# Compact embedding layout with overlapping stationary reads, double-buffered picked ids, and one-hot building shared between the Vector and Scalar engines

A Trainium2 kernel in raw Bass, reviewed for correctness before it was run.

## The reference

~~~python
import numpy as np
import jax
import jax.numpy as jnp
def _softmax(x, axis=-1):
    return jax.nn.softmax(x, axis=axis)
def _gelu(x):
    return jax.nn.gelu(x, approximate=True)
def _silu(x):
    return jax.nn.silu(x)
def _sigmoid(x):
    return jax.nn.sigmoid(x)
def _layernorm(x, axis=-1, eps=1e-05):
    m = jnp.mean(x, axis=axis, keepdims=True)
    v = jnp.var(x, axis=axis, keepdims=True)
    return (x - m) / jnp.sqrt(v + eps)
def _scatter_add(tgt, idx, src, axis=0):
    return tgt.at[idx].add(src)
def _segment_sum(src, seg, n):
    return jax.ops.segment_sum(src, seg, n)
kernel_name = 'mk_dlrm_tower_d1_rec_r8_4334e6'
def setup_inputs(seed: int=0):
    np.random.seed(seed)
    _w = jnp.asarray
    def _rec_inputs():
        import jax
        import jax.numpy as jnp
        _tk = jax.random.key(seed)
        dense_ctx = jax.random.normal(jax.random.fold_in(_tk, 190), (512, 16), jnp.float32)
        ids = jnp.stack([jax.random.randint(jax.random.fold_in(_tk, 200 + f), (512,), 0, v, jnp.int32) for f, v in enumerate([125000, 12500, 12500, 1250, 12500, 1000, 12500, 1250, 1250, 12500, 1000, 12500, 1000, 1250, 12500, 1250, 1250, 1250, 1250, 12500, 1250, 1250, 1250, 1000, 1000, 1000, 1250])], axis=1)
        tbl_0 = 0.05 * jax.random.normal(jax.random.fold_in(_tk, 500 + 0), (125000, 128), jnp.float32)
        tbl_1 = 0.05 * jax.random.normal(jax.random.fold_in(_tk, 500 + 1), (12500, 128), jnp.float32)
        tbl_2 = 0.05 * jax.random.normal(jax.random.fold_in(_tk, 500 + 2), (12500, 128), jnp.float32)
        tbl_3 = 0.05 * jax.random.normal(jax.random.fold_in(_tk, 500 + 3), (1250, 128), jnp.float32)
        tbl_4 = 0.05 * jax.random.normal(jax.random.fold_in(_tk, 500 + 4), (12500, 128), jnp.float32)
        tbl_5 = 0.05 * jax.random.normal(jax.random.fold_in(_tk, 500 + 5), (1000, 128), jnp.float32)
        tbl_6 = 0.05 * jax.random.normal(jax.random.fold_in(_tk, 500 + 6), (12500, 128), jnp.float32)
        tbl_7 = 0.05 * jax.random.normal(jax.random.fold_in(_tk, 500 + 7), (1250, 128), jnp.float32)
        tbl_8 = 0.05 * jax.random.normal(jax.random.fold_in(_tk, 500 + 8), (1250, 128), jnp.float32)
        tbl_9 = 0.05 * jax.random.normal(jax.random.fold_in(_tk, 500 + 9), (12500, 128), jnp.float32)
        tbl_10 = 0.05 * jax.random.normal(jax.random.fold_in(_tk, 500 + 10), (1000, 128), jnp.float32)
        tbl_11 = 0.05 * jax.random.normal(jax.random.fold_in(_tk, 500 + 11), (12500, 128), jnp.float32)
        tbl_12 = 0.05 * jax.random.normal(jax.random.fold_in(_tk, 500 + 12), (1000, 128), jnp.float32)
        tbl_13 = 0.05 * jax.random.normal(jax.random.fold_in(_tk, 500 + 13), (1250, 128), jnp.float32)
        tbl_14 = 0.05 * jax.random.normal(jax.random.fold_in(_tk, 500 + 14), (12500, 128), jnp.float32)
        tbl_15 = 0.05 * jax.random.normal(jax.random.fold_in(_tk, 500 + 15), (1250, 128), jnp.float32)
        tbl_16 = 0.05 * jax.random.normal(jax.random.fold_in(_tk, 500 + 16), (1250, 128), jnp.float32)
        tbl_17 = 0.05 * jax.random.normal(jax.random.fold_in(_tk, 500 + 17), (1250, 128), jnp.float32)
        tbl_18 = 0.05 * jax.random.normal(jax.random.fold_in(_tk, 500 + 18), (1250, 128), jnp.float32)
        tbl_19 = 0.05 * jax.random.normal(jax.random.fold_in(_tk, 500 + 19), (12500, 128), jnp.float32)
        tbl_20 = 0.05 * jax.random.normal(jax.random.fold_in(_tk, 500 + 20), (1250, 128), jnp.float32)
        tbl_21 = 0.05 * jax.random.normal(jax.random.fold_in(_tk, 500 + 21), (1250, 128), jnp.float32)
        tbl_22 = 0.05 * jax.random.normal(jax.random.fold_in(_tk, 500 + 22), (1250, 128), jnp.float32)
        tbl_23 = 0.05 * jax.random.normal(jax.random.fold_in(_tk, 500 + 23), (1000, 128), jnp.float32)
        tbl_24 = 0.05 * jax.random.normal(jax.random.fold_in(_tk, 500 + 24), (1000, 128), jnp.float32)
        tbl_25 = 0.05 * jax.random.normal(jax.random.fold_in(_tk, 500 + 25), (1000, 128), jnp.float32)
        tbl_26 = 0.05 * jax.random.normal(jax.random.fold_in(_tk, 500 + 26), (1250, 128), jnp.float32)
        _rk = jax.random.fold_in(_tk, 7)
        W_top1 = 0.0521996 * jax.random.normal(jax.random.fold_in(_tk, 801), (367, 512), jnp.float32)
        W_top2 = 0.0441942 * jax.random.normal(jax.random.fold_in(_tk, 802), (512, 256), jnp.float32)
        W_top3 = 0.0625 * jax.random.normal(jax.random.fold_in(_tk, 803), (256, 1), jnp.float32)
        b_top1 = jnp.zeros((512,), jnp.float32)
        b_top2 = jnp.zeros((256,), jnp.float32)
        return (dense_ctx, ids, tbl_0, tbl_1, tbl_2, tbl_3, tbl_4, tbl_5, tbl_6, tbl_7, tbl_8, tbl_9, tbl_10, tbl_11, tbl_12, tbl_13, tbl_14, tbl_15, tbl_16, tbl_17, tbl_18, tbl_19, tbl_20, tbl_21, tbl_22, tbl_23, tbl_24, tbl_25, tbl_26, W_top1, b_top1, W_top2, b_top2, W_top3)
    dense_ctx, ids, tbl_0, tbl_1, tbl_2, tbl_3, tbl_4, tbl_5, tbl_6, tbl_7, tbl_8, tbl_9, tbl_10, tbl_11, tbl_12, tbl_13, tbl_14, tbl_15, tbl_16, tbl_17, tbl_18, tbl_19, tbl_20, tbl_21, tbl_22, tbl_23, tbl_24, tbl_25, tbl_26, W_top1, b_top1, W_top2, b_top2, W_top3 = _rec_inputs()
    def _L0_rec_setup():
        import jax, jax.numpy as jnp
        import numpy as np
        NUM_FEATURES = 27
        EMBED_DIM = 128
        BATCH = 4096
        key = jax.random.key(seed)
        inputs = jax.random.normal(key, (BATCH, NUM_FEATURES, EMBED_DIM), dtype=jnp.float32)
        return {'inputs': inputs}
    _L0_rec_all = _L0_rec_setup()
    _L0_rec_in = {k: v for k, v in _L0_rec_all.items() if k in ()}
    del _L0_rec_all
    return {'dense_ctx': dense_ctx, 'ids': ids, 'tbl_0': tbl_0, 'tbl_1': tbl_1, 'tbl_2': tbl_2, 'tbl_3': tbl_3, 'tbl_4': tbl_4, 'tbl_5': tbl_5, 'tbl_6': tbl_6, 'tbl_7': tbl_7, 'tbl_8': tbl_8, 'tbl_9': tbl_9, 'tbl_10': tbl_10, 'tbl_11': tbl_11, 'tbl_12': tbl_12, 'tbl_13': tbl_13, 'tbl_14': tbl_14, 'tbl_15': tbl_15, 'tbl_16': tbl_16, 'tbl_17': tbl_17, 'tbl_18': tbl_18, 'tbl_19': tbl_19, 'tbl_20': tbl_20, 'tbl_21': tbl_21, 'tbl_22': tbl_22, 'tbl_23': tbl_23, 'tbl_24': tbl_24, 'tbl_25': tbl_25, 'tbl_26': tbl_26, 'W_top1': W_top1, 'b_top1': b_top1, 'W_top2': W_top2, 'b_top2': b_top2, 'W_top3': W_top3}
def reference(dense_ctx, ids, tbl_0, tbl_1, tbl_2, tbl_3, tbl_4, tbl_5, tbl_6, tbl_7, tbl_8, tbl_9, tbl_10, tbl_11, tbl_12, tbl_13, tbl_14, tbl_15, tbl_16, tbl_17, tbl_18, tbl_19, tbl_20, tbl_21, tbl_22, tbl_23, tbl_24, tbl_25, tbl_26, W_top1, b_top1, W_top2, b_top2, W_top3):
    import jax
    import jax.numpy as jnp
    def _L0_rec_ref(inputs):
        import jax, jax.numpy as jnp
        import numpy as np
        NUM_FEATURES = 27
        EMBED_DIM = 128
        BATCH = 4096
        interactions = jnp.einsum('bnd,bmd->bnm', inputs, inputs)
        n = inputs.shape[1]
        i, j = jnp.triu_indices(n, k=1)
        return interactions[:, i, j]
    e = jnp.stack([tbl_0[ids[:, 0]], tbl_1[ids[:, 1]], tbl_2[ids[:, 2]], tbl_3[ids[:, 3]], tbl_4[ids[:, 4]], tbl_5[ids[:, 5]], tbl_6[ids[:, 6]], tbl_7[ids[:, 7]], tbl_8[ids[:, 8]], tbl_9[ids[:, 9]], tbl_10[ids[:, 10]], tbl_11[ids[:, 11]], tbl_12[ids[:, 12]], tbl_13[ids[:, 13]], tbl_14[ids[:, 14]], tbl_15[ids[:, 15]], tbl_16[ids[:, 16]], tbl_17[ids[:, 17]], tbl_18[ids[:, 18]], tbl_19[ids[:, 19]], tbl_20[ids[:, 20]], tbl_21[ids[:, 21]], tbl_22[ids[:, 22]], tbl_23[ids[:, 23]], tbl_24[ids[:, 24]], tbl_25[ids[:, 25]], tbl_26[ids[:, 26]]], axis=1)
    z = _L0_rec_ref(e)
    z = z.reshape(z.shape[0], -1)
    h = jnp.concatenate([z, dense_ctx], axis=1)
    h = jnp.maximum(h @ W_top1 + b_top1, 0.0)
    h = jnp.maximum(h @ W_top2 + b_top2, 0.0)
    y = h @ W_top3
    return y
_drawn_inputs = setup_inputs
def setup_inputs(seed=0):
    import zlib
    import numpy as np
    out = dict(_drawn_inputs(seed))
    spreads = {'b_top1': (0.0, 0.1), 'b_top2': (0.0, 0.1)}
    factors = {}
    for name, (base, spread) in spreads.items():
        noise = np.random.default_rng([zlib.crc32(name.encode()), seed]).standard_normal(out[name].shape)
        drawn = base * np.exp(spread * noise) if base else spread * noise
        out[name] = jnp.asarray(drawn.astype(out[name].dtype))
    for name, factor in factors.items():
        out[name] = (out[name] * factor).astype(out[name].dtype)
    return out
~~~

## The kernel before

This version passed the check below.

~~~python
import concourse.bass as bass
from concourse import mybir
from contextlib import ExitStack
def dlrm_tower(nc, dense_rows, ids, picked_ids, gathered_tables, picked_tables,
               w1_chunks, b1_cols, w2, b2_cols, w3_cols, out):
    fp32 = mybir.dt.float32
    bf16 = mybir.dt.bfloat16
    fp16 = mybir.dt.float16
    i32 = mybir.dt.int32
    ALU = mybir.AluOpType
    ACT = mybir.ActivationFunctionType
    P = 128
    B, FG = ids.shape
    FP = picked_ids.shape[0]
    F = FG + FP
    D = gathered_tables[0].shape[1]
    T = B // P
    S = 4
    G = P // S
    Q = 32
    QUADS = [list(range(f, min(f + 4, FG))) for f in range(0, FG, 4)]
    NQ = len(QUADS)
    GB = 4
    GU = 2 * GB
    U = G // GU
    J = F - 1
    W = (J - TAIL) // 2
    DN = dense_rows.shape[0]
    BLOCK_ROWS = [W * W, W * W, W * W, J * TAIL]
    ROWS = BLOCK_ROWS[:3] + [BLOCK_ROWS[3] + DN]
    NC = len(ROWS)
    N1 = w2.shape[0] // P
    N2 = w2.shape[1] // P
    ORDER = [0, 2, 1, 3]
    V = 125
    CH = [t.shape[0] // V for t in picked_tables]
    CM = max(CH)
    BUFS = 2
    ctx = ExitStack()
    with ctx:
        def sb(name, shape, dt=fp32):
            return ctx.enter_context(nc.sbuf_tensor(name, shape, dt))
        def pb(name, shape, dt=fp32):
            return ctx.enter_context(nc.psum_tensor(name, shape, dt))
        def sem(name):
            return ctx.enter_context(nc.semaphore(name))
        ids_sb = sb("ids_sb", [P, T, FG], i32)
        pick_ids = sb("pick_ids", [V, FP, B], i32)
        pick_half = sb("pick_half", [V, 2, B], fp16)
        row_int = sb("row_int", [V, 2, CM], i32)
        row_no = sb("row_no", [V, 2, CM])
        table = sb("table", [V, 2, CM, D])
        parts = sb("parts", [V, BUFS, 2, CM, D], mybir.dt.float32r)
        hot = sb("hot", [V, BUFS, CM, B], mybir.dt.float32r)
        ident = sb("ident", [P, P])
        rows = sb("rows", [P, 2, FG, D])
        ET = sb("ET", [P, T, G, S, Q])
        gram = sb("gram", [P, 2, J, G])
        zT = sb("zT", [P, T, NC, P])
        w1_sb = sb("w1_sb", [P, NC, N1 * P])
        w2_sb = sb("w2_sb", [P, N1, N2 * P])
        w3_sb = sb("w3_sb", [P, N2])
        b1_sb = sb("b1_sb", [P, N1])
        b2_sb = sb("b2_sb", [P, N2])
        h1 = sb("h1", [P, N1, P])
        h2 = sb("h2", [P, N2, P])
        y_sb = sb("y_sb", [1, B])
        psT = pb("psT", [P, 2, 4, P])
        psG = pb("psG", [P, 2, 2, 512])
        psH = pb("psH", [P, 2, 4, P])
        psY = psH[0:1, 0, 3, :]
        def h1_psum(t, n):
            return psG[:, n // 2, n % 2, 0:P] if t == T - 1 else psH[:, n // 2, n % 2, :]
        psP = psG[:, :, 0, :]
        blocks = nc.dram_tensor("pair_blocks", (T, 2, P, W * G), fp32, kind="Internal").ap()
        tail = nc.dram_tensor("pair_tail", (T, P, TAIL * G), fp32, kind="Internal").ap()
        ids_in = sem("ids_in")
        ident_zero = sem("ident_zero")
        ident_ready = sem("ident_ready")
        pad_zero = sem("pad_zero")
        gram_zero = sem("gram_zero")
        w1_in = sem("w1_in")
        w2_in = sem("w2_in")
        small_in = sem("small_in")
        dense_in = sem("dense_in")
        gathered = [[sem(f"gathered_{t}_{q}") for q in range(NQ)] for t in range(T)]
        pick_ids_in = [sem(f"pick_ids_in_{k}") for k in range(FP)]
        row_int_ready = sem("row_int_ready")
        row_no_ready = sem("row_no_ready")
        table_in = [sem(f"table_in_{k}") for k in range(FP)]
        half_ready = sem("half_ready")
        hot_ready = sem("hot_ready")
        high_ready = sem("high_ready")
        rest_ready = sem("rest_ready")
        middle_ready = sem("middle_ready")
        low_ready = sem("low_ready")
        filled = sem("filled")
        picked = sem("picked")
        picked_out = sem("picked_out")
        et_dve = sem("et_dve")
        et_act = sem("et_act")
        multiplied = sem("multiplied")
        gram_dve = sem("gram_dve")
        gram_act = sem("gram_act")
        blocks_out = [sem(f"blocks_out_{t}") for t in range(T)]
        tail_out = [sem(f"tail_out_{t}") for t in range(T)]
        chunk_in = [[sem(f"chunk_in_{t}_{c}") for c in range(NC)] for t in range(T)]
        l1_done = sem("l1_done")
        l2_done = sem("l2_done")
        l3_done = sem("l3_done")
        h1_dve = sem("h1_dve")
        h1_act = sem("h1_act")
        h2_dve = sem("h2_dve")
        h2_act = sem("h2_act")
        y_ready = sem("y_ready")
        out_done = sem("out_done")
        BY_DVE = [n >= NQ and n % 2 == 0 for n in range(T * NQ)]
        def wait_copied(eng, n):
            if sum(BY_DVE[:n]):
                eng.wait_ge(et_dve, sum(BY_DVE[:n]))
            if n - sum(BY_DVE[:n]):
                eng.wait_ge(et_act, n - sum(BY_DVE[:n]))
        def quad_views(n):
            fs = QUADS[n % NQ]
            return (ET[:, n // NQ, :, :, fs[0]:fs[-1] + 1],
                    psT[:, n % 2, 0:len(fs), :].rearrange("d f (s g) -> d g s f", s=S))
        def unit_views(m, s):
            t, u = divmod(m, U)
            src = psG[Q * s:Q * s + J, m % 2, :, 0:GB * S * J].rearrange(
                "i b (g c) -> i b g c", c=S * J)[:, :, :, J * s:J * (s + 1)]
            dst = gram[Q * s:Q * s + J, t % 2, :, GU * u:GU * (u + 1)].rearrange("i j (b g) -> i b g j", g=GB)
            return dst, src
        steps = []
        for t in range(T):
            for u in range(U):
                steps.append(("unit", U * t + u))
                if t < T - 1 and u >= 1:
                    steps.append(("quad", NQ * (t + 1) + u - 1))
            if t < T - 1:
                rest = [("quad", NQ * (t + 1) + q) for q in range(U - 1, NQ)]
                layers = [("layer1", t - 1), ("layer2", t - 1), ("layer3", t - 1)] if t >= 1 else []
                for x in range(max(len(rest), len(layers))):
                    steps += layers[x:x + 1] + rest[x:x + 1]
        steps += [("layer1", T - 2), ("layer2", T - 2), ("chunk", 0), ("chunk", 1), ("layer3", T - 2),
                  ("chunk", 2), ("chunk", 3), ("relu1", T - 1), ("layer2", T - 1), ("layer3", T - 1)]
        block = ctx.enter_context(nc.Block())
        @block.sync
        def _(sp):
            sp.dma_start(ids_sb[:, :, :], ids.rearrange("(t p) f -> p t f", p=P)).then_inc(ids_in, 16)
            for k in range(FP):
                if k >= 1:
                    sp.dma_start(pick_ids[:, k, :], picked_ids[k].partition_broadcast(V)).then_inc(pick_ids_in[k], 16)
                if k >= 2:
                    sp.wait_ge(low_ready, k - 1)
                sp.dma_start(table[:, k % 2, 0:CH[k], :],
                             picked_tables[k].rearrange("(p c) d -> p c d", c=CH[k])).then_inc(table_in[k], 16)
            sp.dma_start(w1_sb[:, :, :], w1_chunks).then_inc(w1_in, 16)
            sp.dma_start(zT[BLOCK_ROWS[3]:ROWS[3], :, 3, :],
                         dense_rows.rearrange("k (t p) -> k t p", p=P)).then_inc(dense_in, 16)
            sp.dma_start(w2_sb[:, :, :], w2.rearrange("(k p) n -> p k n", p=P)).then_inc(w2_in, 16)
            sp.dma_start(b1_sb[:, :], b1_cols).then_inc(small_in, 16)
            sp.dma_start(b2_sb[:, :], b2_cols).then_inc(small_in, 16)
            sp.dma_start(w3_sb[:, :], w3_cols).then_inc(small_in, 16)
            def read_rows(t, c, block, i0, ni, w):
                src = block.rearrange("(s i) (j g) -> s i j g", s=S, g=G)[:, i0:i0 + ni, :, :].rearrange(
                    "s i j g -> (i j) s g")
                sp.dma_start(zT[0:ni * w, t, c, :].rearrange("r (s g) -> r s g", s=S), src
                             ).then_inc(chunk_in[t][c], 16)
            for t in range(T):
                sp.wait_ge(gram_dve, U * (t + 1))
                sp.wait_ge(gram_act, U * (t + 1))
                sp.dma_start(blocks[t].rearrange("b p c -> p b c"),
                             gram[:, t % 2, 0:2 * W, :].rearrange("p (b j) g -> p b (j g)", b=2)
                             ).then_inc(blocks_out[t], 16)
                sp.dma_start(tail[t], gram[:, t % 2, 2 * W:J, :].rearrange("p j g -> p (j g)")
                             ).then_inc(tail_out[t], 16)
                sp.wait_ge(blocks_out[t], 16)
                read_rows(t, 0, blocks[t, 0], 0, W, W)
                read_rows(t, 1, blocks[t, 1], 0, W, W)
                read_rows(t, 2, blocks[t, 1], W, W, W)
                sp.wait_ge(tail_out[t], 16)
                read_rows(t, 3, tail[t], 0, J, TAIL)
            sp.wait_ge(y_ready, T)
            sp.dma_start(out.rearrange("b o -> o b"), y_sb[:, :]).then_inc(out_done, 16)
            sp.wait_ge(out_done, 16)
        @block.gpsimd
        def _(pool):
            pool.memset(ident[:, :], 0.0).then_inc(ident_zero, 1)
            pool.wait_ge(ident_zero, 1)
            pool.affine_select(out=ident[:, :], in_=ident[:, :], compare_op=ALU.not_equal, fill=1.0, base=0,
                               pattern=[[-1, P]], channel_multiplier=1).then_inc(ident_ready, 1)
            pool.iota(row_int[:, 0, :], pattern=[[1, CM]], base=0, channel_multiplier=min(CH)).then_inc(row_int_ready, 1)
            pool.iota(row_int[:, 1, :], pattern=[[1, CM]], base=0, channel_multiplier=max(CH)).then_inc(row_int_ready, 1)
            pool.wait_ge(ids_in, 16)
            for t in range(T):
                if t >= 2:
                    pool.wait_ge(filled, NQ * (t - 1))
                for q in range(NQ):
                    for f in QUADS[q]:
                        pool.indirect_dma_start(
                            out=rows[:, t % 2, f, :], out_offset=None, in_=gathered_tables[f],
                            in_offset=bass.IndirectOffsetOnAxis(ap=ids_sb[:, t, f:f + 1], axis=0),
                        ).then_inc(gathered[t][q], 16)
        @block.tensor
        def _(pe):
            def transposes(n):
                t, q = divmod(n, NQ)
                pe.wait_ge(gathered[t][q], 16 * len(QUADS[q]))
                if n >= 2:
                    wait_copied(pe, n - 1)
                for x, f in enumerate(QUADS[q]):
                    last = pe.transpose(psT[:, n % 2, x, :], rows[:, t % 2, f, :], ident[:, :])
                last.then_inc(filled, 1)
            def pick(k):
                if k >= 2:
                    pe.wait_ge(picked_out, k - 1)
                for x, ready in enumerate((high_ready, low_ready)):
                    pe.wait_ge(ready, k + 1)
                    for c in range(CH[k]):
                        if x == 0:
                            pe.wait_ge(hot_ready, sum(CH[:k]) + c + 1)
                        last = pe.matmul(psP[:, k % 2, :], parts[:, k % BUFS, x, c, :], hot[:, k % BUFS, c, :],
                                         start=x == 0 and c == 0, stop=x == 1 and c == CH[k] - 1)
                last.then_inc(picked, 1)
            def product_unit(m):
                t, u = divmod(m, U)
                if u == 0:
                    wait_copied(pe, NQ * (t + 1))
                if m == 0:
                    pe.wait_ge(picked_out, FP)
                if m >= 2:
                    pe.wait_ge(gram_dve, m - 1)
                    pe.wait_ge(gram_act, m - 1)
                for x in range(GU):
                    group = ET[:, t, GU * u + x, :, :]
                    stationary = group.rearrange("d s f -> d (s f)")[:, 0:Q * (S - 1) + J]
                    o = psG[0:Q * (S - 1) + J, m % 2, x // GB, S * J * (x % GB):S * J * (x % GB + 1)]
                    last = pe.matmul(o, stationary, group[:, :, 1:F], start=True, stop=True)
                last.then_inc(multiplied, 1)
            def layer1(t):
                for c in range(NC):
                    pe.wait_ge(chunk_in[t][c], 16)
                if t == 0:
                    pe.wait_ge(w1_in, 16)
                    pe.wait_ge(dense_in, 16)
                else:
                    pe.wait_ge(y_ready, t)
                    pe.wait_ge(h2_act, t)
                for n in range(N1):
                    for c in range(NC):
                        last = pe.matmul(psH[:, n // 2, n % 2, :], w1_sb[0:ROWS[c], c, P * n:P * (n + 1)],
                                         zT[0:ROWS[c], t, c, :], start=c == 0, stop=c == NC - 1)
                    if n % 2 == 1:
                        last.then_inc(l1_done, 1)
            def last_layer1(c):
                if c == 0:
                    pe.wait_ge(gram_dve, U * T)
                    pe.wait_ge(gram_act, U * T)
                pe.wait_ge(chunk_in[T - 1][c], 16)
                for n in ORDER:
                    last = pe.matmul(psG[:, n // 2, n % 2, 0:P], w1_sb[0:ROWS[c], c, P * n:P * (n + 1)],
                                     zT[0:ROWS[c], T - 1, c, :], start=c == 0, stop=c == NC - 1)
                    if c == NC - 1:
                        last.then_inc(l1_done, 1)
            def layer2(t):
                if t == 0:
                    pe.wait_ge(w2_in, 16)
                if t < T - 1:
                    pe.wait_ge(h1_dve, 2 * (t + 1))
                    pe.wait_ge(h1_act, 2 * (t + 1))
                for k in ORDER:
                    pe.wait_ge(h1_dve if k < 2 else h1_act, 2 * t + 1 + k % 2)
                    for n in range(N2):
                        last = pe.matmul(psH[:, n, 2, :], w2_sb[:, k, P * n:P * (n + 1)], h1[:, k, :],
                                         start=k == ORDER[0], stop=k == ORDER[-1])
                        if k == ORDER[-1]:
                            last.then_inc(l2_done, 1)
            def layer3(t):
                if t == 0:
                    pe.wait_ge(small_in, 48)
                pe.wait_ge(h2_dve, t + 1)
                pe.wait_ge(h2_act, t + 1)
                for k in range(N2):
                    last = pe.matmul(psY, w3_sb[:, k:k + 1], h2[:, k, :], start=k == 0, stop=k == N2 - 1)
                last.then_inc(l3_done, 1)
            pe.wait_ge(ident_ready, 1)
            for x in range(max(FP, NQ)):
                if x < FP:
                    pick(x)
                if x < NQ:
                    transposes(x)
            pe.wait_ge(pad_zero, T)
            for step, x in steps:
                if step == "unit":
                    product_unit(x)
                elif step == "quad":
                    transposes(x)
                elif step == "layer1":
                    layer1(x)
                elif step == "layer2":
                    layer2(x)
                elif step == "layer3":
                    layer3(x)
                elif step == "chunk":
                    last_layer1(x)
        @block.vector
        def _(dve):
            def quad_copy(n):
                if BY_DVE[n]:
                    dve.wait_ge(filled, n + 1)
                    dve.tensor_copy(*quad_views(n)).then_inc(et_dve, 1)
            def halve(k):
                dve.wait_ge(pick_ids_in[k], 16)
                dve.tensor_copy(pick_half[:, k % 2, :], pick_ids[:, k, :]).then_inc(half_ready, 1)
                dve.wait_ge(half_ready, k + 1)
            def make_hot(k, chunks):
                for c in chunks:
                    no = row_no[:, int(CH[k] != min(CH)), c:c + 1]
                    dve.tensor_scalar(hot[:, k % BUFS, c, :], pick_ids[:, k, :], no, None, ALU.is_equal
                                      ).then_inc(hot_ready, 1)
            def split_rest(k):
                pass
            def split_low(k):
                dve.wait_ge(high_ready, k + 1)
                dve.tensor_tensor(parts[:, k % BUFS, 1, 0:CH[k], :], table[:, k % 2, 0:CH[k], :],
                                  parts[:, k % BUFS, 0, 0:CH[k], :], ALU.subtract).then_inc(low_ready, 1)
            def unit_copies(m):
                if m // U >= 2:
                    dve.wait_ge(blocks_out[m // U - 2], 16)
                    dve.wait_ge(tail_out[m // U - 2], 16)
                dve.wait_ge(multiplied, m + 1)
                dve.tensor_copy(*unit_views(m, 0))
                dve.tensor_copy(*unit_views(m, 1)).then_inc(gram_dve, 1)
            def relu1(t):
                for n in range(2):
                    dve.wait_ge(l1_done, 2 * t + 1 + (2 * n if t == T - 1 else 0))
                    dve.tensor_scalar(h1[:, n, :], h1_psum(t, n), b1_sb[:, n:n + 1], 0.0, ALU.add, ALU.max
                                      ).then_inc(h1_dve, 1)
            def relu2(t):
                dve.wait_ge(l2_done, N2 * t + 1)
                dve.tensor_scalar(h2[:, 0, :], psH[:, 0, 2, :], b2_sb[:, 0:1], 0.0, ALU.add, ALU.max
                                  ).then_inc(h2_dve, 1)
            def take_y(t):
                dve.wait_ge(l3_done, t + 1)
                dve.tensor_copy(y_sb[:, P * t:P * (t + 1)], psY).then_inc(y_ready, 1)
            dve.memset(gram[:, :, :, :].rearrange("p b j g -> p (b j g)"), 0.0).then_inc(gram_zero, 1)
            dve.wait_ge(gram_zero, 1)
            dve.wait_ge(row_int_ready, 2)
            dve.tensor_copy(row_no[:, :, :], row_int[:, :, :]).then_inc(row_no_ready, 1)
            dve.wait_ge(row_no_ready, 1)
            for k in range(FP):
                halve(k)
                if k >= BUFS:
                    dve.wait_ge(picked, k - BUFS + 1)
                make_hot(k, range(CH[k] // 2))
                split_rest(k)
                make_hot(k, range(CH[k] // 2, CH[k]))
                split_low(k)
                if 1 <= k <= T:
                    dve.memset(ET[:, k - 1, :, :, F:Q].rearrange("d g s f -> d (g s) f"), 0.0).then_inc(pad_zero, 1)
            dve.wait_ge(small_in, 48)
            for step, x in steps:
                if step == "unit":
                    unit_copies(x)
                elif step == "quad":
                    quad_copy(x)
                elif step in ("layer1", "relu1"):
                    relu1(x)
                elif step == "layer2":
                    relu2(x)
                elif step == "layer3":
                    take_y(x)
        @block.scalar
        def _(act):
            def quad_copy(n):
                if not BY_DVE[n]:
                    act.wait_ge(filled, n + 1)
                    act.copy(*quad_views(n)).then_inc(et_act, 1)
            def pick_copy(k):
                act.wait_ge(picked, k + 1)
                act.copy(ET[:, :, :, :, FG + k], psP[:, k % 2, :].rearrange("d (t s g) -> d t g s", t=T, s=S)
                         ).then_inc(picked_out, 1)
            def split(k):
                whole = table[:, k % 2, 0:CH[k], :]
                act.wait_ge(table_in[k], 16)
                if k >= BUFS:
                    act.wait_ge(picked, k - BUFS + 1)
                act.copy(parts[:, k % BUFS, 0, 0:CH[k], :], whole).then_inc(high_ready, 1)
            def unit_copies(m):
                if m // U >= 2:
                    act.wait_ge(blocks_out[m // U - 2], 16)
                    act.wait_ge(tail_out[m // U - 2], 16)
                act.wait_ge(multiplied, m + 1)
                act.copy(*unit_views(m, 2))
                act.copy(*unit_views(m, 3)).then_inc(gram_act, 1)
            def relu1(t):
                for n in range(2, 4):
                    act.wait_ge(l1_done, 2 * t + 2 + (2 * (n - 2) if t == T - 1 else 0))
                    act.activation(h1[:, n, :], h1_psum(t, n), ACT.Relu, bias=b1_sb[:, n:n + 1]).then_inc(h1_act, 1)
            def relu2(t):
                act.wait_ge(l2_done, N2 * (t + 1))
                act.activation(h2[:, 1, :], psH[:, 1, 2, :], ACT.Relu, bias=b2_sb[:, 1:2]).then_inc(h2_act, 1)
            act.dma_start(pick_ids[:, 0, :], picked_ids[0].partition_broadcast(V)).then_inc(pick_ids_in[0], 16)
            split(0)
            for x in range(max(FP, NQ)):
                if x + 1 < FP:
                    split(x + 1)
                if x < FP:
                    pick_copy(x)
                if x < NQ:
                    quad_copy(x)
            act.wait_ge(small_in, 48)
            act.wait_ge(gram_zero, 1)
            for step, x in steps:
                if step == "unit":
                    unit_copies(x)
                elif step == "quad":
                    quad_copy(x)
                elif step in ("layer1", "relu1"):
                    relu1(x)
                elif step == "layer2":
                    relu2(x)
def feature_order(sizes, picked):
    by_size = sorted(range(len(sizes)), key=lambda f: (-sizes[f], f))
    gather, pick = by_size[:-picked], by_size[-picked:]
    return gather, pick
def chunk_rows(features, n_dense):
    n = len(features)
    w = (n - 1 - TAIL) // 2
    def pair(i, j):
        a, b = sorted((features[i], features[j]))
        return a * n - a * (a + 1) // 2 + b - a - 1 if i < j else -1
    chunks = [[pair(i, j) for i in range(w) for j in range(1, w + 1)],
              [pair(i, j) for i in range(w) for j in range(w + 1, 2 * w + 1)],
              [pair(i, j) for i in range(w, 2 * w) for j in range(w + 1, 2 * w + 1)],
              [pair(i, j) for i in range(n - 1) for j in range(n - TAIL, n)]]
    chunks[3] += [n * (n - 1) // 2 + x for x in range(n_dense)]
    return [c + [-1] * (128 - len(c)) for c in chunks]
PICKED = 7
TAIL = 4
def kernel(**inputs):
    import numpy as np
    import concourse.bacc as bacc
    from concourse.bass_utils import run_bass_kernel_spmd
    def columns(v):
        return np.ascontiguousarray(np.asarray(v).reshape(-1, 128).T)
    ids = np.asarray(inputs["ids"])
    n_dense = inputs["dense_ctx"].shape[1]
    gather, pick = feature_order([inputs[f"tbl_{f}"].shape[0] for f in range(ids.shape[1])], PICKED)
    w1 = np.asarray(inputs["W_top1"])
    w1_chunks = np.zeros((128, 4, w1.shape[1]), w1.dtype)
    for c, chunk in enumerate(chunk_rows(gather + pick, n_dense)):
        for p, row in enumerate(chunk):
            if row >= 0:
                w1_chunks[p, c] = w1[row]
    arrays = {
        "in_dense": np.ascontiguousarray(np.asarray(inputs["dense_ctx"]).T),
        "in_ids": np.ascontiguousarray(ids[:, gather]),
        "in_picked_ids": np.ascontiguousarray(ids[:, pick].T),
        "in_w1": w1_chunks,
        "in_b1": columns(inputs["b_top1"]),
        "in_w2": np.ascontiguousarray(inputs["W_top2"]),
        "in_b2": columns(inputs["b_top2"]),
        "in_w3": columns(inputs["W_top3"]),
    }
    for f in gather + pick:
        arrays[f"in_tbl_{f}"] = np.ascontiguousarray(inputs[f"tbl_{f}"])
    nc = bacc.Bacc("TRN2", target_bir_lowering=False, num_devices=1)
    aps = {name: nc.dram_tensor(name, a.shape, mybir.dt.from_np(a.dtype), kind="ExternalInput").ap()
           for name, a in arrays.items()}
    out = nc.dram_tensor("out_y", (ids.shape[0], 1), mybir.dt.float32, kind="ExternalOutput").ap()
    dlrm_tower(nc, aps["in_dense"], aps["in_ids"], aps["in_picked_ids"],
               [aps[f"in_tbl_{f}"] for f in gather], [aps[f"in_tbl_{f}"] for f in pick],
               aps["in_w1"], aps["in_b1"], aps["in_w2"], aps["in_b2"], aps["in_w3"], out)
    r = run_bass_kernel_spmd(nc, [arrays], core_ids=[0])
    return r.results[0]["out_y"]
~~~

## The change

The change packs `ET` at 27 floats per sample instead of 32 and lets the stationary operand of each product read 32 columns per sample through a hand-built access pattern, so that only five pad floats per batch tile need zeroing. The ids of the small tables become double-buffered, and the unused half-precision copy goes. The last one-hot chunk of each table moves from the Vector engine to the Scalar engine as `Relu(1 - |row - id|)`, which shortens the Vector engine's share of the picking phase. The picked tables are taken in reverse order, so the ten-chunk table comes last.

~~~diff
--- before.py
+++ after.py
@@ -3,10 +3,9 @@
 from contextlib import ExitStack
 def dlrm_tower(nc, dense_rows, ids, picked_ids, gathered_tables, picked_tables,
                w1_chunks, b1_cols, w2, b2_cols, w3_cols, out):
     fp32 = mybir.dt.float32
-    bf16 = mybir.dt.bfloat16
-    fp16 = mybir.dt.float16
+    fp32r = mybir.dt.float32r
     i32 = mybir.dt.int32
     ALU = mybir.AluOpType
     ACT = mybir.ActivationFunctionType
     P = 128
@@ -17,8 +16,9 @@
     T = B // P
     S = 4
     G = P // S
     Q = 32
+    PAD = Q - F
     QUADS = [list(range(f, min(f + 4, FG))) for f in range(0, FG, 4)]
     NQ = len(QUADS)
     GB = 4
     GU = 2 * GB
@@ -34,9 +34,8 @@
     ORDER = [0, 2, 1, 3]
     V = 125
     CH = [t.shape[0] // V for t in picked_tables]
     CM = max(CH)
-    BUFS = 2
     ctx = ExitStack()
     with ctx:
         def sb(name, shape, dt=fp32):
             return ctx.enter_context(nc.sbuf_tensor(name, shape, dt))
@@ -44,18 +43,18 @@
             return ctx.enter_context(nc.psum_tensor(name, shape, dt))
         def sem(name):
             return ctx.enter_context(nc.semaphore(name))
         ids_sb = sb("ids_sb", [P, T, FG], i32)
-        pick_ids = sb("pick_ids", [V, FP, B], i32)
-        pick_half = sb("pick_half", [V, 2, B], fp16)
+        pick_ids = sb("pick_ids", [V, 2, B], i32)
         row_int = sb("row_int", [V, 2, CM], i32)
         row_no = sb("row_no", [V, 2, CM])
         table = sb("table", [V, 2, CM, D])
-        parts = sb("parts", [V, BUFS, 2, CM, D], mybir.dt.float32r)
-        hot = sb("hot", [V, BUFS, CM, B], mybir.dt.float32r)
+        parts = sb("parts", [V, 2, 2, CM, D], fp32r)
+        distance = sb("distance", [V, B])
+        hot = sb("hot", [V, 2, CM, B], fp32r)
         ident = sb("ident", [P, P])
         rows = sb("rows", [P, 2, FG, D])
-        ET = sb("ET", [P, T, G, S, Q])
+        ET = sb("ET", [P, T, G * S * F + PAD])
         gram = sb("gram", [P, 2, J, G])
         zT = sb("zT", [P, T, NC, P])
         w1_sb = sb("w1_sb", [P, NC, N1 * P])
         w2_sb = sb("w2_sb", [P, N1, N2 * P])
@@ -87,13 +86,12 @@
         pick_ids_in = [sem(f"pick_ids_in_{k}") for k in range(FP)]
         row_int_ready = sem("row_int_ready")
         row_no_ready = sem("row_no_ready")
         table_in = [sem(f"table_in_{k}") for k in range(FP)]
-        half_ready = sem("half_ready")
+        distance_ready = sem("distance_ready")
+        last_hot_ready = sem("last_hot_ready")
         hot_ready = sem("hot_ready")
         high_ready = sem("high_ready")
-        rest_ready = sem("rest_ready")
-        middle_ready = sem("middle_ready")
         low_ready = sem("low_ready")
         filled = sem("filled")
         picked = sem("picked")
         picked_out = sem("picked_out")
@@ -113,17 +111,20 @@
         h2_dve = sem("h2_dve")
         h2_act = sem("h2_act")
         y_ready = sem("y_ready")
         out_done = sem("out_done")
+        def row_number(k, c):
+            return row_no[:, int(CH[k] != min(CH)), c:c + 1]
+        embeddings = ET[:, :, 0:G * S * F].rearrange("d t (g s f) -> d t g s f", s=S, f=F)
         BY_DVE = [n >= NQ and n % 2 == 0 for n in range(T * NQ)]
         def wait_copied(eng, n):
             if sum(BY_DVE[:n]):
                 eng.wait_ge(et_dve, sum(BY_DVE[:n]))
             if n - sum(BY_DVE[:n]):
                 eng.wait_ge(et_act, n - sum(BY_DVE[:n]))
         def quad_views(n):
             fs = QUADS[n % NQ]
-            return (ET[:, n // NQ, :, :, fs[0]:fs[-1] + 1],
+            return (embeddings[:, n // NQ, :, :, fs[0]:fs[-1] + 1],
                     psT[:, n % 2, 0:len(fs), :].rearrange("d f (s g) -> d g s f", s=S))
         def unit_views(m, s):
             t, u = divmod(m, U)
             src = psG[Q * s:Q * s + J, m % 2, :, 0:GB * S * J].rearrange(
@@ -147,10 +148,13 @@
         @block.sync
         def _(sp):
             sp.dma_start(ids_sb[:, :, :], ids.rearrange("(t p) f -> p t f", p=P)).then_inc(ids_in, 16)
             for k in range(FP):
+                if k >= 2:
+                    sp.wait_ge(hot_ready, sum(CH[:k - 1]) - (k - 1))
+                    sp.wait_ge(last_hot_ready, k - 1)
                 if k >= 1:
-                    sp.dma_start(pick_ids[:, k, :], picked_ids[k].partition_broadcast(V)).then_inc(pick_ids_in[k], 16)
+                    sp.dma_start(pick_ids[:, k % 2, :], picked_ids[k].partition_broadcast(V)).then_inc(pick_ids_in[k], 16)
                 if k >= 2:
                     sp.wait_ge(low_ready, k - 1)
                 sp.dma_start(table[:, k % 2, 0:CH[k], :],
                              picked_tables[k].rearrange("(p c) d -> p c d", c=CH[k])).then_inc(table_in[k], 16)
@@ -217,10 +221,13 @@
                 for x, ready in enumerate((high_ready, low_ready)):
                     pe.wait_ge(ready, k + 1)
                     for c in range(CH[k]):
                         if x == 0:
-                            pe.wait_ge(hot_ready, sum(CH[:k]) + c + 1)
-                        last = pe.matmul(psP[:, k % 2, :], parts[:, k % BUFS, x, c, :], hot[:, k % BUFS, c, :],
+                            if c < CH[k] - 1:
+                                pe.wait_ge(hot_ready, sum(CH[:k]) - k + c + 1)
+                            else:
+                                pe.wait_ge(last_hot_ready, k + 1)
+                        last = pe.matmul(psP[:, k % 2, :], parts[:, k % 2, x, c, :], hot[:, k % 2, c, :],
                                          start=x == 0 and c == 0, stop=x == 1 and c == CH[k] - 1)
                 last.then_inc(picked, 1)
             def product_unit(m):
                 t, u = divmod(m, U)
@@ -231,11 +238,12 @@
                 if m >= 2:
                     pe.wait_ge(gram_dve, m - 1)
                     pe.wait_ge(gram_act, m - 1)
                 for x in range(GU):
-                    group = ET[:, t, GU * u + x, :, :]
-                    stationary = group.rearrange("d s f -> d (s f)")[:, 0:Q * (S - 1) + J]
-                    o = psG[0:Q * (S - 1) + J, m % 2, x // GB, S * J * (x % GB):S * J * (x % GB + 1)]
+                    first = S * F * (GU * u + x)
+                    group = ET[:, t, first:first + S * F].rearrange("d (s f) -> d s f", s=S)
+                    stationary = bass.AP(tensor=group.tensor, offset=group.offset, ap=[group.ap[0], [F, S], [1, Q]])
+                    o = psG[:, m % 2, x // GB, S * J * (x % GB):S * J * (x % GB + 1)]
                     last = pe.matmul(o, stationary, group[:, :, 1:F], start=True, stop=True)
                 last.then_inc(multiplied, 1)
             def layer1(t):
                 for c in range(NC):
@@ -288,9 +296,9 @@
                 if x < FP:
                     pick(x)
                 if x < NQ:
                     transposes(x)
-            pe.wait_ge(pad_zero, T)
+            pe.wait_ge(pad_zero, 1)
             for step, x in steps:
                 if step == "unit":
                     product_unit(x)
                 elif step == "quad":
@@ -308,23 +316,19 @@
             def quad_copy(n):
                 if BY_DVE[n]:
                     dve.wait_ge(filled, n + 1)
                     dve.tensor_copy(*quad_views(n)).then_inc(et_dve, 1)
-            def halve(k):
+            def make_hot(k):
                 dve.wait_ge(pick_ids_in[k], 16)
-                dve.tensor_copy(pick_half[:, k % 2, :], pick_ids[:, k, :]).then_inc(half_ready, 1)
-                dve.wait_ge(half_ready, k + 1)
-            def make_hot(k, chunks):
-                for c in chunks:
-                    no = row_no[:, int(CH[k] != min(CH)), c:c + 1]
-                    dve.tensor_scalar(hot[:, k % BUFS, c, :], pick_ids[:, k, :], no, None, ALU.is_equal
+                if k >= 2:
+                    dve.wait_ge(picked, k - 1)
+                for c in range(CH[k] - 1):
+                    dve.tensor_scalar(hot[:, k % 2, c, :], pick_ids[:, k % 2, :], row_number(k, c), None, ALU.is_equal
                                       ).then_inc(hot_ready, 1)
-            def split_rest(k):
-                pass
             def split_low(k):
                 dve.wait_ge(high_ready, k + 1)
-                dve.tensor_tensor(parts[:, k % BUFS, 1, 0:CH[k], :], table[:, k % 2, 0:CH[k], :],
-                                  parts[:, k % BUFS, 0, 0:CH[k], :], ALU.subtract).then_inc(low_ready, 1)
+                dve.tensor_tensor(parts[:, k % 2, 1, 0:CH[k], :], table[:, k % 2, 0:CH[k], :],
+                                  parts[:, k % 2, 0, 0:CH[k], :], ALU.subtract).then_inc(low_ready, 1)
             def unit_copies(m):
                 if m // U >= 2:
                     dve.wait_ge(blocks_out[m // U - 2], 16)
                     dve.wait_ge(tail_out[m // U - 2], 16)
@@ -343,22 +347,15 @@
             def take_y(t):
                 dve.wait_ge(l3_done, t + 1)
                 dve.tensor_copy(y_sb[:, P * t:P * (t + 1)], psY).then_inc(y_ready, 1)
             dve.memset(gram[:, :, :, :].rearrange("p b j g -> p (b j g)"), 0.0).then_inc(gram_zero, 1)
-            dve.wait_ge(gram_zero, 1)
+            dve.memset(ET[:, :, G * S * F:], 0.0).then_inc(pad_zero, 1)
             dve.wait_ge(row_int_ready, 2)
             dve.tensor_copy(row_no[:, :, :], row_int[:, :, :]).then_inc(row_no_ready, 1)
             dve.wait_ge(row_no_ready, 1)
             for k in range(FP):
-                halve(k)
-                if k >= BUFS:
-                    dve.wait_ge(picked, k - BUFS + 1)
-                make_hot(k, range(CH[k] // 2))
-                split_rest(k)
-                make_hot(k, range(CH[k] // 2, CH[k]))
+                make_hot(k)
                 split_low(k)
-                if 1 <= k <= T:
-                    dve.memset(ET[:, k - 1, :, :, F:Q].rearrange("d g s f -> d (g s) f"), 0.0).then_inc(pad_zero, 1)
             dve.wait_ge(small_in, 48)
             for step, x in steps:
                 if step == "unit":
                     unit_copies(x)
@@ -377,16 +374,22 @@
                     act.wait_ge(filled, n + 1)
                     act.copy(*quad_views(n)).then_inc(et_act, 1)
             def pick_copy(k):
                 act.wait_ge(picked, k + 1)
-                act.copy(ET[:, :, :, :, FG + k], psP[:, k % 2, :].rearrange("d (t s g) -> d t g s", t=T, s=S)
+                act.copy(embeddings[:, :, :, :, FG + k], psP[:, k % 2, :].rearrange("d (t s g) -> d t g s", t=T, s=S)
                          ).then_inc(picked_out, 1)
-            def split(k):
-                whole = table[:, k % 2, 0:CH[k], :]
+            def split_high(k):
                 act.wait_ge(table_in[k], 16)
-                if k >= BUFS:
-                    act.wait_ge(picked, k - BUFS + 1)
-                act.copy(parts[:, k % BUFS, 0, 0:CH[k], :], whole).then_inc(high_ready, 1)
+                if k >= 2:
+                    act.wait_ge(picked, k - 1)
+                act.copy(parts[:, k % 2, 0, 0:CH[k], :], table[:, k % 2, 0:CH[k], :]).then_inc(high_ready, 1)
+            def make_last_hot(k):
+                act.wait_ge(pick_ids_in[k], 16)
+                act.activation(distance[:, :], pick_ids[:, k % 2, :], ACT.Abs, bias=row_number(k, CH[k] - 1),
+                               scale=-1.0).then_inc(distance_ready, 1)
+                act.wait_ge(distance_ready, k + 1)
+                act.activation(hot[:, k % 2, CH[k] - 1, :], distance[:, :], ACT.Relu, bias=1.0, scale=-1.0
+                               ).then_inc(last_hot_ready, 1)
             def unit_copies(m):
                 if m // U >= 2:
                     act.wait_ge(blocks_out[m // U - 2], 16)
                     act.wait_ge(tail_out[m // U - 2], 16)
@@ -400,12 +403,15 @@
             def relu2(t):
                 act.wait_ge(l2_done, N2 * (t + 1))
                 act.activation(h2[:, 1, :], psH[:, 1, 2, :], ACT.Relu, bias=b2_sb[:, 1:2]).then_inc(h2_act, 1)
             act.dma_start(pick_ids[:, 0, :], picked_ids[0].partition_broadcast(V)).then_inc(pick_ids_in[0], 16)
-            split(0)
+            act.wait_ge(row_no_ready, 1)
+            split_high(0)
+            make_last_hot(0)
             for x in range(max(FP, NQ)):
                 if x + 1 < FP:
-                    split(x + 1)
+                    split_high(x + 1)
+                    make_last_hot(x + 1)
                 if x < FP:
                     pick_copy(x)
                 if x < NQ:
                     quad_copy(x)
@@ -422,9 +428,9 @@
                     relu2(x)
 def feature_order(sizes, picked):
     by_size = sorted(range(len(sizes)), key=lambda f: (-sizes[f], f))
     gather, pick = by_size[:-picked], by_size[-picked:]
-    return gather, pick
+    return gather, pick[::-1]
 def chunk_rows(features, n_dense):
     n = len(features)
     w = (n - 1 - TAIL) // 2
     def pair(i, j):
~~~

## The check

The check is the build for the chip, then a run in the instruction-level simulator with its race detector on. The run must end, and the outputs must be finite and agree with the reference within bounds. The ways it can end:

A. it passes
B. a data race: two accesses to the same memory (SBUF, PSUM or DRAM) that nothing orders, a PSUM bank conflict among them
C. a semaphore race: a wait that different increments can meet, or an increment or clear that is not ordered with a wait and can change what the wait sees
D. deadlock or hang: instructions wait on each other for ever, whether the build finds the cycle, the simulator stops, or the run times out
E. NaN or inf turns up in an output or on the way
F. wrong values: finite, but they differ from the reference by more than the check allows
G. a read of memory that was never written or still holds another tile's data, or an access out of bounds
H. the build refuses the kernel: no space, an operand or instruction that the hardware rules do not allow, or a check of the builder such as low-precision accumulation
I. the chip stops the program with an error

## The review, before the run

The sizes are B=512, T=4, F=27, FG=20, FP=7, S=4, G=32, PAD=5 and U=4. Reversing `pick` gives CH = [8,8,8,8,8,8,10]. Ids, tables and `chunk_rows` all take the same `gather + pick`, so the order stays consistent. `row_number` selects multiplier 8 or 10 by `CH[k] != min(CH)`, which is right for k=6.

**Stationary pattern.** Sample s of a group starts at 27s and reads 32 floats. Five of them belong to the next sample, the next group or the pad. The last group starts at 108·31=3348, and its last read ends at 3348+81+32=3461, exactly the row length of one t. The extra columns land in output rows 32s+27..32s+31. `unit_views` reads only `Q*s:Q*s+J`, 26 rows, so they are never used. They are also always written: `wait_copied(pe, NQ * (t + 1))` and `picked_out` cover the embeddings, and `pad_zero` ≥ 1 covers all four pads. Dim 0 is still the partition step. The operand has 4·32=128 columns for 128 output partitions. The moving operand already had two free dims.

**Semaphore counts.**
- `hot_ready` gets CH[k]-1 increments per table. The PE waits for `sum(CH[:k]) - k + c + 1`, which is exact, and takes the last chunk from `last_hot_ready` ≥ k+1.
- SP at k=2 waits for `hot_ready` ≥ 7 and `last_hot_ready` ≥ 1, the full readers of table 0. The same holds for later k, so overwriting `pick_ids[:, k % 2, :]` is safe.
- `pad_zero` is one increment against one wait.

**Other buffers.** `parts` and `hot` are rewritten only after `picked` ≥ k-1. On ACT that wait sits in `split_high(k)`, ahead of `make_last_hot(k)`. `hot` slot 0 chunk 7 passes from ACT (k=4) to DVE (k=6), again behind `picked`. `table` is reused behind `low_ready`, as before.

**Deadlock.** ACT runs `split_high(x+1)`, `make_last_hot(x+1)`, `pick_copy(x)`. Table x+1 needs only readers of table x-1 and `picked` ≥ x. PE `pick(x)` needs work that ACT and DVE issued earlier. There is no cycle.

**Removed `dve.wait_ge(gram_zero, 1)`.** The later Vector copies into `gram` overwrite the memset. DVE still waits on its own later `row_no_ready`. The passing version already relied on a later increment covering an earlier instruction, since only the second copy in `unit_copies` increments `gram_dve`. ACT keeps its `gram_zero` wait.

**Least trusted place: `distance`.** It is a single buffer. The read after write is guarded by `act.wait_ge(distance_ready, k + 1)`. The next `Abs` overwrites it after the previous `Relu` read it, and no semaphore closes that pair. `picked` and `pick_ids_in` at that point prove only the `Relu` of an earlier table. All that the two have between them is ACT's in-order queue, with `split_high(k+1)` always in between. A later instruction's writes should not pass an earlier one's reads on a strict FIFO engine; the Trainium skill's page "VectorE: DVE Perf Modes" reports same-engine staleness for a read after a write, not this direction. A detector that demands a semaphore for every same-engine conflict would report it.

**Numerics.** Ids are below 1250, so `row - id` is exact in fp32, and `Relu(1 - d)` is exactly 1 or 0. `hot` is written directly as `fp32r`. The high/low split is unchanged.

**Build.** SBUF use falls: `ET` from 65536 to 55376 bytes per partition and `pick_ids` from 14336 to 4096. PSUM stays at eight banks. New to this kernel are an int32 input to `ACT.Abs`, the constant `bias=1.0` and a two-dim stationary operand. The Trainium skill's page "ScalarE: Activation LUTs" lists abs and relu as fillers in every table set and allows immediate biases.

Chances: A 64, B 22, C 1, D 2, E 1, F 3, G 2, H 5, I 0.

Forecast: A

## The result

The version was refused by the build.

~~~text
AssertionError: matmul: the stationary operand (lhsT) lowers to [[13844, 128], [27, 4], [1, 32]], which must be a [K, M] pattern with exactly one free dimension (got 3 dims including the partition dim); slice or rearrange lhsT so its free dims merge (the compiler back end: "RHS AP can only have one free dimension")
  line 478, in kernel: dlrm_tower(nc, aps["in_dense"], aps["in_ids"], aps["in_picked_ids"],
  line 208, in dlrm_tower: @block.tensor
  line 303, in _: product_unit(x)
  line 246, in product_unit: last = pe.matmul(o, stationary, group[:, :, 1:F], start=True, stop=True)
~~~

## The repair

A later version passed the same check. Against the failing version:

~~~diff
--- before.py
+++ after.py
@@ -17,7 +17,6 @@
     S = 4
     G = P // S
     Q = 32
-    PAD = Q - F
     QUADS = [list(range(f, min(f + 4, FG))) for f in range(0, FG, 4)]
     NQ = len(QUADS)
     GB = 4
@@ -49,11 +48,10 @@
         row_no = sb("row_no", [V, 2, CM])
         table = sb("table", [V, 2, CM, D])
         parts = sb("parts", [V, 2, 2, CM, D], fp32r)
-        distance = sb("distance", [V, B])
         hot = sb("hot", [V, 2, CM, B], fp32r)
         ident = sb("ident", [P, P])
         rows = sb("rows", [P, 2, FG, D])
-        ET = sb("ET", [P, T, G * S * F + PAD])
+        ET = sb("ET", [P, T, G, S, Q])
         gram = sb("gram", [P, 2, J, G])
         zT = sb("zT", [P, T, NC, P])
         w1_sb = sb("w1_sb", [P, NC, N1 * P])
@@ -114,7 +112,6 @@
         out_done = sem("out_done")
         def row_number(k, c):
             return row_no[:, int(CH[k] != min(CH)), c:c + 1]
-        embeddings = ET[:, :, 0:G * S * F].rearrange("d t (g s f) -> d t g s f", s=S, f=F)
         BY_DVE = [n >= NQ and n % 2 == 0 for n in range(T * NQ)]
         def wait_copied(eng, n):
             if sum(BY_DVE[:n]):
@@ -123,7 +120,7 @@
                 eng.wait_ge(et_act, n - sum(BY_DVE[:n]))
         def quad_views(n):
             fs = QUADS[n % NQ]
-            return (embeddings[:, n // NQ, :, :, fs[0]:fs[-1] + 1],
+            return (ET[:, n // NQ, :, :, fs[0]:fs[-1] + 1],
                     psT[:, n % 2, 0:len(fs), :].rearrange("d f (s g) -> d g s f", s=S))
         def unit_views(m, s):
             t, u = divmod(m, U)
@@ -239,10 +236,9 @@
                     pe.wait_ge(gram_dve, m - 1)
                     pe.wait_ge(gram_act, m - 1)
                 for x in range(GU):
-                    first = S * F * (GU * u + x)
-                    group = ET[:, t, first:first + S * F].rearrange("d (s f) -> d s f", s=S)
-                    stationary = bass.AP(tensor=group.tensor, offset=group.offset, ap=[group.ap[0], [F, S], [1, Q]])
-                    o = psG[:, m % 2, x // GB, S * J * (x % GB):S * J * (x % GB + 1)]
+                    group = ET[:, t, GU * u + x, :, :]
+                    stationary = group.rearrange("d s f -> d (s f)")[:, 0:Q * (S - 1) + J]
+                    o = psG[0:Q * (S - 1) + J, m % 2, x // GB, S * J * (x % GB):S * J * (x % GB + 1)]
                     last = pe.matmul(o, stationary, group[:, :, 1:F], start=True, stop=True)
                 last.then_inc(multiplied, 1)
             def layer1(t):
@@ -297,7 +293,7 @@
                     pick(x)
                 if x < NQ:
                     transposes(x)
-            pe.wait_ge(pad_zero, 1)
+            pe.wait_ge(pad_zero, T)
             for step, x in steps:
                 if step == "unit":
                     product_unit(x)
@@ -348,7 +344,6 @@
                 dve.wait_ge(l3_done, t + 1)
                 dve.tensor_copy(y_sb[:, P * t:P * (t + 1)], psY).then_inc(y_ready, 1)
             dve.memset(gram[:, :, :, :].rearrange("p b j g -> p (b j g)"), 0.0).then_inc(gram_zero, 1)
-            dve.memset(ET[:, :, G * S * F:], 0.0).then_inc(pad_zero, 1)
             dve.wait_ge(row_int_ready, 2)
             dve.tensor_copy(row_no[:, :, :], row_int[:, :, :]).then_inc(row_no_ready, 1)
             dve.wait_ge(row_no_ready, 1)
@@ -375,7 +370,7 @@
                     act.copy(*quad_views(n)).then_inc(et_act, 1)
             def pick_copy(k):
                 act.wait_ge(picked, k + 1)
-                act.copy(embeddings[:, :, :, :, FG + k], psP[:, k % 2, :].rearrange("d (t s g) -> d t g s", t=T, s=S)
+                act.copy(ET[:, :, :, :, FG + k], psP[:, k % 2, :].rearrange("d (t s g) -> d t g s", t=T, s=S)
                          ).then_inc(picked_out, 1)
             def split_high(k):
                 act.wait_ge(table_in[k], 16)
@@ -383,12 +378,18 @@
                     act.wait_ge(picked, k - 1)
                 act.copy(parts[:, k % 2, 0, 0:CH[k], :], table[:, k % 2, 0:CH[k], :]).then_inc(high_ready, 1)
             def make_last_hot(k):
+                columns = hot[:, k % 2, CH[k] - 1, :]
                 act.wait_ge(pick_ids_in[k], 16)
-                act.activation(distance[:, :], pick_ids[:, k % 2, :], ACT.Abs, bias=row_number(k, CH[k] - 1),
+                act.activation(columns, pick_ids[:, k % 2, :], ACT.Abs, bias=row_number(k, CH[k] - 1),
                                scale=-1.0).then_inc(distance_ready, 1)
                 act.wait_ge(distance_ready, k + 1)
-                act.activation(hot[:, k % 2, CH[k] - 1, :], distance[:, :], ACT.Relu, bias=1.0, scale=-1.0
+                act.activation(columns, columns, ACT.Relu, bias=1.0, scale=-1.0
                                ).then_inc(last_hot_ready, 1)
+            def zero_pads(t):
+                act.wait_ge(gram_zero, 1)
+                act.copy(ET[:, t, :, :, F:Q].rearrange("d g s f -> d (g s) f"),
+                         gram[:, 0, 0:S * (Q - F), :].rearrange("d f g -> d (f g)").rearrange(
+                             "d (x f) -> d x f", f=Q - F)).then_inc(pad_zero, 1)
             def unit_copies(m):
                 if m // U >= 2:
                     act.wait_ge(blocks_out[m // U - 2], 16)
@@ -415,6 +416,8 @@
                     pick_copy(x)
                 if x < NQ:
                     quad_copy(x)
+                if x < T:
+                    zero_pads(x)
             act.wait_ge(small_in, 48)
             act.wait_ge(gram_zero, 1)
             for step, x in steps:
~~~

## Which parts matter

Each of these was run through the same check:

- only the part of the repair at lines 242 to 300 (from `first = S * F * (GU * u + x)`) of the failing version: was refused by the build ("IndexError: too many indices for AP: access pattern is 3-dimensional, but 5 were indexed /   line 477, in kernel: dlrm_tower(nc, aps["in_dense"], aps["in_ids"], aps["in_picked_ids"], /   line 208, in dlrm_tower: @block.tensor")
- only the part of the repair at lines 351 to 378 (from `dve.memset(ET[:, :, G * S * F:], 0.0).then_inc(pad_zero, 1)`) of the failing version: was refused by the build, as before
- only the part of the repair at lines 386 to 418 (from `act.wait_ge(pick_ids_in[k], 16)`) of the failing version: was refused by the build, as before
- the repair without its part at lines 20 to 20 (from `PAD = Q - F`) of the failing version: passed the check
- the repair without its part at lines 117 to 126 (from `embeddings = ET[:, :, 0:G * S * F].rearrange("d t (g s f) -> d t g s f`) of the failing version: was refused by the build ("IndexError: slice (Some(0), Some(3456), None) for dimension 2 is out of range [0, 32] for [128, 4, 32, 4, 32] /   line 482, in kernel: dlrm_tower(nc, aps["in_dense"], aps["in_ids"], aps["in_picked_ids"], /   line 115, in dlrm_tower: embeddings = ET[:, :, 0:G * S * F].rearrange("d t (g s f) -> d t g s f", s=S, f=F)")
- the repair without its part at lines 242 to 300 (from `first = S * F * (GU * u + x)`) of the failing version: was refused by the build ("IndexError: slice (Some(0), Some(108), None) for dimension 2 is out of range [0, 32] for [128, 4, 32, 4, 32] /   line 482, in kernel: dlrm_tower(nc, aps["in_dense"], aps["in_ids"], aps["in_picked_ids"], /   line 205, in dlrm_tower: @block.tensor")

## Why

The fault is the stationary operand built in `product_unit`: `stationary = bass.AP(tensor=group.tensor, offset=group.offset, ap=[group.ap[0], [F, S], [1, Q]])`. With F=27, S=4 and Q=32 it lowers to the printed `[[13844, 128], [27, 4], [1, 32]]`. The 13844 is T·(G·S·F + PAD) = 4·(3456 + 5), one partition row of the compact `ET`.

The two free dims could merge only if the outer step equalled the inner run, 32·1. It is 27, because the reads are meant to overlap by five columns. No rearrange can turn that into a single step, and the builder demands "exactly one free dimension" for lhsT.

The assertion comes while the tensor engine's stream is being written. The first entry of `steps` is `("unit", 0)`, and its first matmul already carries this pattern. The picking matmuls and transposes written before it raised nothing.

The version before the change merged cleanly. Its `ET` was `[P, T, G, S, Q]`, so samples lay 32 apart with rows of 32. `group.rearrange("d s f -> d (s f)")[:, 0:Q * (S - 1) + J]` was then one run of 122 columns. The moving operand `group[:, :, 1:F]` has two free dims in the passing and the failing versions alike. The message concerns the stationary side only.

**What removes the fault.** The repair restores `ET = sb("ET", [P, T, G, S, Q])` and the merged `stationary`, with `o` cut back to `Q * (S - 1) + J` rows. The illegal operand is gone and the whole check passes, so this is a cure. It gives up the compact layout to get there.

The runs show that the pieces go together:
- Only lines 242 to 300 fail with "access pattern is 3-dimensional, but 5 were indexed", because the five-index `group` needs the padded tensor.
- The repair without those lines fails on the slice 0 to 108 against a dimension of 32.
- The repair without lines 117 to 126 fails on the slice 0 to 3456, because `embeddings` still assumes the flat row.

**Companions of the layout.** In the padded layout the 122 columns include the pads of three of the four samples, so every tile's pads must be written. `zero_pads(t)` does this for T tiles, against `pe.wait_ge(pad_zero, T)`. It copies 20 rows of zeroed `gram` times 32, which is 640 values, the 128·5 pads of one tile. Lines 351 to 378 alone, and lines 386 to 418 alone, were refused as before. Leaving either out of the full repair was not run.

**Unrelated.** Keeping `PAD = Q - F` still passes. Writing `Abs` into the `hot` slot in place of `distance` does not touch the refused operand.

**Not settled.** The failing version never reached the simulator, so it is not known whether a separate `distance` buffer would have passed the race detector. The repaired version keeps the int32 input to `ACT.Abs`, `bias=1.0`, the double-buffered ids and the reversed `pick`, and passes with them.

## On a chip

The program was refused before there was anything to run. The tool message attributes the rule to the compiler back end ("RHS AP can only have one free dimension"), so the operand would not get to a chip through that path. Nothing shown says what the silicon would do with this overlapping fp32 stationary pattern.

## The review in hindsight

The review reached the faulty operand and cleared it on the wrong grounds. It wrote "Dim 0 is still the partition step. The operand has 4·32=128 columns for 128 output partitions. The moving operand already had two free dims." That carried a permission over from the moving operand to the stationary one without checking it.

The Build paragraph then listed "a two-dim stationary operand" as new. The page it cited supports only the abs, relu and bias items, so this novelty stayed open. H received 5, and `distance` was named the least trusted place.

The code held a warning. The old line merged the dims with `rearrange("d s f -> d (s f)")` before slicing. Every other matmul stationary, such as `w1_sb[0:ROWS[c], c, P * n:P * (n + 1)]`, `parts[:, k % 2, x, c, :]` and `w3_sb[:, k:k + 1]`, also has one free dim. A hand-built pattern with step 27 and run 32 cannot be merged, so it was the only operand of its form in the kernel.

The bounds arithmetic was right: the row of 3461 floats agrees with the printed 13844. The doubts about `ACT.Abs` on int32 and `bias=1.0` were settled by the repaired version, which keeps both and passes.

## What to carry to other kernels

When a layout change touches a matmul, write out the stationary operand as step and count pairs and see whether its free dims merge into one; the builder refused this plain fp32 matmul because they do not. The moving operand in this kernel passed with two free dims, so what one operand accepts proves nothing about the other. Overlapping rows, where the step is shorter than the run, cannot merge, so a hand-built pattern of that form deserves the first look.
